# Wider normalisation groups and an eight-slot activation ring in phase one, with the last low-part subtractions of the A operand split, reordered and partly moved to the Pool engine

A Trainium2 kernel in raw Bass, reviewed for correctness before it was run.

## The reference

~~~python
import numpy as np
import jax
import jax.numpy as jnp
def _softmax(x, axis=-1):
    return jax.nn.softmax(x, axis=axis)
def _gelu(x):
    return jax.nn.gelu(x, approximate=True)
def _silu(x):
    return jax.nn.silu(x)
def _sigmoid(x):
    return jax.nn.sigmoid(x)
def _layernorm(x, axis=-1, eps=1e-05):
    m = jnp.mean(x, axis=axis, keepdims=True)
    v = jnp.var(x, axis=axis, keepdims=True)
    return (x - m) / jnp.sqrt(v + eps)
def _scatter_add(tgt, idx, src, axis=0):
    return tgt.at[idx].add(src)
def _segment_sum(src, seg, n):
    return jax.ops.segment_sum(src, seg, n)
kernel_name = 'mk_adj_preln_d1_adj_r2_5f6166'
def setup_inputs(seed: int=0):
    np.random.seed(seed)
    _w = jnp.asarray
    def _rec_inputs():
        import jax
        import jax.numpy as jnp
        _gk = jax.random.key(seed)
        x = 7.22e-05 + 1 * jax.random.normal(jax.random.fold_in(_gk, 1), (64, 128, 1024), jnp.float32)
        _a = jax.random.bernoulli(jax.random.fold_in(_gk, 2), 0.03125, (128, 128))
        _a = jnp.logical_or(_a, jnp.swapaxes(_a, -1, -2))
        _a = jnp.logical_or(_a, jnp.eye(128, dtype=bool))
        _af = _a.astype(jnp.float32)
        _af = _af * jax.random.uniform(jax.random.fold_in(_gk, 3), (128, 128), jnp.float32, 0.05, 0.27663)
        adj = _af
        return (x, adj)
    x, adj = _rec_inputs()
    def _L0_gnn_setup():
        import jax, jax.numpy as jnp
        import numpy as np
        N, B, T = (1024, 16, 128)
        key = jax.random.key(seed)
        k1, k2, k3, k4 = jax.random.split(key, 4)
        x = jax.random.normal(k1, (B, T, N), dtype=jnp.float32)
        weight = jax.random.normal(k2, (T, T), dtype=jnp.float32) * (1.0 / np.sqrt(T))
        bias = jax.random.normal(k3, (T,), dtype=jnp.float32) * 0.01
        u = jax.random.uniform(k4, (N * N, 2), dtype=jnp.float32, minval=1e-06, maxval=1.0 - 1e-06)
        gumbel = -jnp.log(-jnp.log(u))
        return {'x': x, 'weight': weight, 'bias': bias, 'gumbel': gumbel}
    _L0_gnn_all = _L0_gnn_setup()
    _L0_gnn_in = {k: v for k, v in _L0_gnn_all.items() if k in ('bias', 'gumbel')}
    del _L0_gnn_all
    return {'x': x, 'adj': adj, 'L0_gnn_bias': _L0_gnn_in['bias'], 'L0_gnn_gumbel': _L0_gnn_in['gumbel']}
def reference(x, adj, L0_gnn_bias, L0_gnn_gumbel):
    import jax
    import jax.numpy as jnp
    def _L0_gnn_ref(x, weight, bias, gumbel):
        import jax, jax.numpy as jnp
        import numpy as np
        N, B, T = (1024, 16, 128)
        xp = jnp.transpose(x, (2, 0, 1))
        n = xp.shape[0]
        xs = jax.lax.stop_gradient(xp)
        x_avg = xs.mean(axis=1)
        x_norm = x_avg / jnp.maximum(jnp.linalg.norm(x_avg, axis=-1, keepdims=True), 1e-12)
        sim = (x_norm @ x_norm.T + 1.0) * 0.5
        sim_flat = sim.reshape(-1)
        score0 = sim_flat + gumbel[:, 0]
        score1 = 1.0 - sim_flat + gumbel[:, 1]
        adj = (score0 > score1).astype(xp.dtype).reshape(n, n)
        adj_sym = jnp.clip(adj + adj.T, 0.0, 1.0)
        nmask = jnp.clip(adj_sym + jnp.eye(n, dtype=xp.dtype), 0.0, 1.0)
        common = nmask @ nmask.T
        max_common = common.max()
        valid = adj_sym * (common > 1.0).astype(xp.dtype) > 0
        struct = jnp.where(valid, common / max_common * common, 0.0)
        W = adj * struct
        deg = W.sum(axis=0)
        dinv = jnp.where(deg > 0, deg ** (-0.5), 0.0)
        Wn = dinv[:, None] * W * dinv[None, :]
        xw = jnp.einsum('nbt,to->nbo', xp, weight)
        out = jnp.einsum('sd,sbt->dbt', Wn, xw) + bias
        return jnp.transpose(out, (1, 2, 0))
    h = jnp.maximum(_layernorm(x, axis=-1), 0.0)
    x = x + _L0_gnn_ref(h, adj, L0_gnn_bias, L0_gnn_gumbel)
    return x
_drawn_inputs = setup_inputs
def setup_inputs(seed=0):
    import zlib
    import numpy as np
    out = dict(_drawn_inputs(seed))
    spreads = {}
    factors = {'L0_gnn_bias': 6.683, 'L0_gnn_gumbel': 5.902}
    for name, (base, spread) in spreads.items():
        noise = np.random.default_rng([zlib.crc32(name.encode()), seed]).standard_normal(out[name].shape)
        drawn = base * np.exp(spread * noise) if base else spread * noise
        out[name] = jnp.asarray(drawn.astype(out[name].dtype))
    for name, factor in factors.items():
        out[name] = (out[name] * factor).astype(out[name].dtype)
    return out
~~~

## The kernel before

This version passed the check below.

Parts that the change does not touch are left out, as marked.

~~~python
from contextlib import ExitStack
import concourse.bass as bass
from concourse import mybir
ALU = mybir.AluOpType
ACT = mybir.ActivationFunctionType
AX_X = mybir.AxisListType.X
F32 = mybir.dt.float32
F16 = mybir.dt.float16
BF16 = mybir.dt.bfloat16
P = 128
BODY1 = 16
KEPT = (0, 8)
POOL_SUMS = (0, 3, 6, 8, 12)
BODY = 8
RESIDENT = 0
GUMBEL_SLOTS = 7
EPS = 1e-5
NORM_MIN = 1e-12
TINY = 1e-30
COMMON_SCALE = 0.125
W_SCALE = 1024.0
Y_SCALE = 256.0
def gnn_kernel(nc, x, adj, bias, gumbel, out):
    B, T, N = x.shape
    C = N // P
    H = 512
    TRIPS1, TRIPS = B // BODY1, B // BODY
    HALF = BODY1 // 2
    PAIRS = BODY // 2
    HC = C // 2
    NP, NT, NK = len(POOL_SUMS), BODY1 - len(POOL_SUMS), len(KEPT)
    TENSOR_SUMS = tuple(j for j in range(BODY1) if j not in POOL_SUMS)
    assert T == P and N == 2 * H and B % BODY == B % BODY1 == 0 and NK * TRIPS1 == TRIPS and PAIRS % 2 == 0 and RESIDENT == 0
    gumbel_rows = gumbel.rearrange("(c p d) g -> c p (d g)", p=P, d=N)
    bias_col = bias.rearrange("(t o) -> t o", o=1)
    with ExitStack() as ctx:
        def sb(name, shape, dt=F32):
            return ctx.enter_context(nc.sbuf_tensor(name, shape, dt))
        def sem(name):
            return ctx.enter_context(nc.semaphore(name))
        xring = sb("xring", [P, BODY, N])
        hring = sb("hring", [P, 4, N])
        ybuf = sb("ybuf", [P, 7, N])
        zbuf = sb("zbuf", [P, 4, N])
        obuf = sb("obuf", [P, 4, N])
        a16 = sb("a16", [P, 2, 7, HC, H], F16)
        p5 = sb("p5", [P, H])
        xw_res = sb("xw_res", [P, TRIPS, N])
# ... lines 49 to 52 left out
        w = sb("w", [P, P])
        w_abs = sb("w_abs", [P, P])
        w_inv = sb("w_inv", [P, P])
        w_unit = sb("w_unit", [P, P])
        w16 = sb("w16", [P, 2, P], F16)
        w_sum = sb("w_sum", [P, 1])
        bias_sb = sb("bias_sb", [P, 1])
        stats = sb("stats", [P, 4, 12])
        moments = sb("moments", [P, BODY1, 2])
        var_eps = sb("var_eps", [P, 2])
        neg_mean = sb("neg_mean", [P, 2])
        eps = sb("eps", [P, 2])
        minus_one = sb("minus_one", [P, 2])
        neg_half = sb("neg_half", [P, C])
        rstd = sb("rstd", [P, B])
        nbias = sb("nbias", [P, B])
        norm2 = sb("norm2", [P, C])
        rnorm = sb("rnorm", [P, C])
        degree = sb("degree", [P, C])
        has_deg = sb("has_deg", [P, C])
        dinv_raw = sb("dinv_raw", [P, C])
        dinv = sb("dinv", [P, C])
# ... lines 75 to 78 left out
        top = sb("top", [1, 2])
        top_b = sb("top_b", [P, 2])
        small = sb("small", [P, 4])
        adjm = xring[:, 0:4, :].bitcast(BF16).rearrange("p a (b n) -> p (a b) n", b=2)
        nmask = xring[:, 4:8, :].bitcast(BF16).rearrange("p a (b n) -> p (a b) n", b=2)
        S, sq, diag, xn = (hring[:, k, :] for k in range(4))
        x1 = ([xring[:, k, :] for k in range(8)] + [ybuf[:, k, :] for k in range(7)] + [obuf[:, 0, :]])
        gum = a16[:, :, :, :, :].bitcast(F32).rearrange("p k m c n -> p (k m c n)").rearrange(
            "p (r n) -> p r n", r=GUMBEL_SLOTS)
        acc = zbuf[:, 0, :]
        sim_s = [ybuf[:, k, :] for k in (0, 1)]
        score0 = [ybuf[:, k, :] for k in (2, 3)]
        nscore1 = [ybuf[:, k, :] for k in (4, 5)]
        com2 = [ybuf[:, k, :] for k in range(4)]
        cmask = [ybuf[:, 4 + k // 2, :].bitcast(BF16)[:, k % 2 * N:(k % 2 + 1) * N] for k in range(4)]
        t32 = [obuf[:, k:k + 2, :].rearrange("p a (b n) -> p (a b) n", b=2) for k in (0, 2)]
        z = zbuf[:, :, :].rearrange("p a (b n) -> p (a b) n", b=2)
        y16 = ybuf[:, :, :].bitcast(F16).rearrange("p a n -> p (a n)").rearrange(
            "p (q k u n) -> p q k u n", q=2, k=2, u=7)
        h32 = hring[:, 2, :]
        diag_f = hring[:, 3, :]
        row_fb = hring[:, 3, :]
        h16 = [hring[:, k, :].bitcast(F16).rearrange("p (k n) -> p k n", k=2) for k in (0, 1)]
        o = [[obuf[:, 2 * q + b, :] for b in (0, 1)] for q in (0, 1)]
        ps = ctx.enter_context(nc.psum_tensor("ps", [P, 8, H], F32))
        pair = [ps[:, 2 * k:2 * k + 2, :].rearrange("p a n -> p (a n)") for k in range(4)]
# ... lines 105 to 117 left out
        s_consts = sem("consts_loaded")
        s_x1 = [sem(f"x1_loaded{j}") for j in range(BODY1)]
        s_gum = [sem(f"gumbel_loaded{k}") for k in range(C)]
        s_x2 = [sem(f"x2_loaded{j}") for j in range(BODY)]
# ... lines 122 to 157 left out
        s_t3 = sem("t3_ready")
        s_ahi = sem("a_high_ready")
        s_alo = sem("a_low_ready")
        s_dsum = sem("chunk_summed")
# ... lines 162 to 177 left out
        s_yhi = sem("y_high_ready")
        s_y = sem("y_ready")
        s_mm = sem("product_ready")
        s_v = sem("partial_sum_read")
        s_c = sem("block_read")
        s_c22 = sem("c22_ready")
        s_scaled = sem("result_scaled")
        s_out = sem("out_ready")
        block = ctx.enter_context(nc.Block())
        def a32(e):
            return hring[:, e, :] if e < 4 else zbuf[:, e - 4, :]
        CHUNKS = [c + HC * k for c in range(HC) for k in (0, 1)]
        LO, HI = slice(0, H), slice(H, N)
        GROUPS = ((0, 2), (2, 1), (3, 2), (5, 2))
        @block.sync
        def _(sp):
            for q in s_store:
                sp.sem_inc(q, 16)
            sp.dma_start(w[:], adj).then_inc(s_consts, 16)
            sp.dma_start(bias_sb[:], bias_col).then_inc(s_consts, 16)
            for j in range(BODY1):
                sp.dma_start(x1[j], x[j]).then_inc(s_x1[j], 16)
            with sp.Fori(1, TRIPS1) as i:
                for j in range(BODY1):
                    sp.wait_ge(s_h, BODY1 * (i - 1) + j + 1)
                    sp.dma_start(x1[j], x[BODY1 * i + j]).then_inc(s_x1[j], 16)
            for c in range(C):
                if c >= GUMBEL_SLOTS:
# ... lines 206 to 209 left out
            for j in (1, 2, 3, 0, 4, 5, 6, 7):
                sp.dma_start(xring[:, j, :], x[j]).then_inc(s_x2[j], 16)
            def store_and_reload(i, j, more):
                sp.wait_ge(s_out, BODY * i + j + 1)
                sp.dma_start(out[BODY * i + j], o[j // 2 % 2][j % 2]).then_inc(s_store[j % 4], 16)
                if more:
                    sp.dma_start(xring[:, j, :], x[BODY * (i + 1) + j]).then_inc(s_x2[j], 16)
            with sp.Fori(0, TRIPS - 1) as i:
                for j in range(BODY):
                    store_and_reload(i, j, True)
            for j in range(BODY):
                store_and_reload(TRIPS - 1, j, False)
            for q in s_store:
                sp.wait_ge(q, 16 * (B // 4 + 1))
        @block.gpsimd
        def _(pool):
            nc.gpsimd.memset(neg_half[:], -0.5).then_inc(s_pchain, 1)
            nc.gpsimd.memset(eps[:], EPS).then_inc(s_pchain, 1)
            nc.gpsimd.memset(minus_one[:], -1.0).then_inc(s_pchain, 1)
            nc.gpsimd.memset(acc, 0.0).then_inc(s_pchain, 1)
            nc.gpsimd.memset(ones[:], 1.0).then_inc(s_pchain, 1)
            pool.wait_ge(s_pchain, 5)
            nc.gpsimd.affine_select(out=ident[:], in_=ones[:], compare_op=ALU.is_equal, fill=0.0, base=0,
                                    pattern=[[-1, P]], channel_multiplier=1).then_inc(s_ident, 1)
            pool.wait_ge(s_ident, 1)
            nc.gpsimd.tensor_copy(ident16[:], ident[:]).then_inc(s_ident, 1)
            def norms(i, q):
                a = 2 * (q % HALF)
                done = 5 + 3 * (HALF * i + q)
                pool.wait_ge(s_mom, BODY1 * i + 2 * q + 2)
                nc.gpsimd.tensor_tensor(var_eps[:], moments[:, a:a + 2, 1], eps[:],
                                        ALU.add).then_inc(s_pchain, 1)
                nc.gpsimd.tensor_tensor(neg_mean[:], moments[:, a:a + 2, 0], minus_one[:],
                                        ALU.mult).then_inc(s_pchain, 1)
                pool.wait_ge(s_pchain, done + 2)
                r = rstd[:, bass.ds(BODY1 * i + 2 * q, 2)]
                nc.gpsimd.tensor_tensor(r, var_eps[:], neg_half[:, 0:2], ALU.pow).then_inc(s_pchain, 1)
                pool.wait_ge(s_pchain, done + 3)
                nc.gpsimd.tensor_tensor(nbias[:, bass.ds(BODY1 * i + 2 * q, 2)], neg_mean[:], r,
                                        ALU.mult).then_inc(s_norm, 1)
                pool.wait_ge(s_norm, HALF * (i + 1) + q + 1)
            def add(i, j):
                k = POOL_SUMS.index(j)
                pool.wait_ge(s_h, BODY1 * i + j + 1)
                pool.wait_ge(s_hpool, NP * (i + 1) + k)
                nc.gpsimd.tensor_tensor(acc, acc, hring[:, j % 4, :], ALU.add).then_inc(s_hpool, 1)
            pool.sem_inc(s_hpool, NP)
            pool.sem_inc(s_norm, HALF)
            def sums(i, more):
                for j in range(BODY1):
                    if j in POOL_SUMS:
                        add(i, j)
                    if j % 2 == 1 and (more or j // 2 + 2 < HALF):
                        norms(i, j // 2 + 2)
            norms(0, 0)
            norms(0, 1)
            with pool.Fori(0, TRIPS1 - 1) as i:
                sums(i, True)
            sums(TRIPS1 - 1, False)
            pool.wait_ge(s_n2s, 1)
            nc.gpsimd.tensor_tensor(rnorm[:], norm2[:], neg_half[:], ALU.pow).then_inc(s_rn, 1)
            for c in range(C):
                pool.wait_ge(s_sims, c + 1)
                pool.wait_ge(s_gum[c], 16)
                if c >= 2:
                    pool.wait_ge(s_adj, c - 1)
                nc.gpsimd.tensor_tensor(score0[c % 2], sim_s[c % 2],
                                        gum[:, c % GUMBEL_SLOTS, :].rearrange("p (d g) -> p g d", g=2)[:, 0, :],
                                        ALU.add).then_inc(s_sc0, 1)
            for e in range(C):
                c = e // 2
                if e < C - 1:
                    pool.wait_ge(s_cm, e + 1)
                    pool.wait_ge(s_com2, e + 1)
                    nc.gpsimd.tensor_tensor(a32(e), com2[e % 4], cmask[e % 4], ALU.mult).then_inc(s_a32, 1)
                if e % 2 == 1:
                    pool.wait_ge(s_a32, e + 1)
                    if c >= 2:
                        pool.wait_ge(s_alo, 3 * (c - 1))
                    nc.gpsimd.tensor_tensor(t32[c % 2][:, 2, :], a32(e)[:, HI], a32(e - 1)[:, HI],
                                            ALU.subtract).then_inc(s_t3, 1)
            pool.wait_ge(s_dchain, 4)
            nc.gpsimd.tensor_tensor(dinv_raw[:], degree[:], neg_half[:], ALU.pow).then_inc(s_pow, 1)
            with pool.Fori(0, TRIPS * PAIRS) as r:
                pool.wait_ge(s_z, 2 * r + 2)
                pool.wait_ge(s_y, 4 * r + 4)
                nc.gpsimd.tensor_tensor(z[:, 4, :], z[:, 0, :], z[:, 3, :], ALU.add).then_inc(s_zs, 1)
                pool.wait_ge(s_zs, 4 * r + 1)
                nc.gpsimd.tensor_tensor(z[:, 5, :], z[:, 4, :], z[:, 1, :], ALU.subtract).then_inc(s_zs, 1)
                nc.gpsimd.tensor_tensor(z[:, 6, :], z[:, 1, :], z[:, 0, :], ALU.subtract).then_inc(s_zs, 1)
                pool.wait_ge(s_zs, 4 * r + 2)
                nc.gpsimd.tensor_tensor(z[:, 7, :], z[:, 2, :], z[:, 5, :], ALU.subtract).then_inc(s_zs, 1)
        @block.scalar
        def _(act):
            def relu1(i, j):
                act.wait_ge(s_norm, HALF * (i + 1) + j // 2 + 1)
                last = (j + BODY1 - 4) % BODY1
                trip = i + 1 if j >= 4 else i
                if last in POOL_SUMS:
                    act.wait_ge(s_hpool, NP * trip + POOL_SUMS.index(last) + 1)
                else:
                    act.wait_ge(s_hpe, NT * trip + TENSOR_SUMS.index(last) + 1)
                t = BODY1 * i + j
                nc.scalar.activation(hring[:, j % 4, :], x1[j], ACT.Relu, bias=nbias[:, bass.ds(t, 1)],
                                     scale=rstd[:, bass.ds(t, 1)]).then_inc(s_h, 1)
            def keep(n):
                act.wait_ge(s_xw1, n + 1)
                nc.scalar.activation(xw_res[:, bass.ds(n, 1), :].rearrange("p a n -> p (a n)"),
                                     ps_xw1, ACT.Copy).then_inc(s_xw1used, 1)
            act.wait_ge(s_wchain, 5)
            nc.scalar.activation(w_unit[:], w_inv[:], ACT.Copy).then_inc(s_w, 1)
            act.sem_inc(s_xw1used, 1)
            with act.Fori(0, TRIPS1) as i:
                for j in range(BODY1):
                    relu1(i, j)
                    if j - 1 in KEPT:
                        keep(NK * i + KEPT.index(j - 1))
            for half, m in enumerate((LO, HI)):
                act.wait_ge(s_S, half + 1)
                nc.scalar.activation(sq[:, m], S[:, m], ACT.Square, scale=1.0 / B).then_inc(s_sq, 1)
            for c in range(C):
                act.wait_ge(s_sim, c + 1)
                if c >= 2:
                    act.wait_ge(s_sc0, c - 1)
                    act.wait_ge(s_sc1, c - 1)
                nc.scalar.activation(sim_s[c % 2], ps_sim[c % 2], ACT.Copy, bias=0.5,
                                     scale=0.5).then_inc(s_sims, 1)
            for c in range(0, C, 2):
# ... lines 338 to 340 left out
            def high_a(c):
                act.wait_ge(s_a32, 2 * c + 2)
                nc.scalar.activation(a16[:, 0, 0, c, :], a32(2 * c)[:, LO], ACT.Copy).then_inc(s_ahi, 1)
                nc.scalar.activation(a16[:, 0, 1:3, c, :], a32(2 * c + 1).rearrange("p (a n) -> p a n", a=2),
                                     ACT.Copy).then_inc(s_ahi, 1)
            def high_t(c):
                act.wait_ge(s_ts, 3 * (c + 1))
                act.wait_ge(s_t3, c + 1)
                nc.scalar.activation(a16[:, 0, 3:7, c, :], t32[c % 2], ACT.Copy).then_inc(s_ahi, 1)
            for e in range(C):
                act.wait_ge(s_com, e + 1)
# ... lines 352 to 360 left out
            def relu2(i, q, b):
# ... lines 362 to 371 left out
                bias, scale = nbias[:, bass.ds(t, 1)], rstd[:, bass.ds(t, 1)]
                nc.scalar.activation(h32, xring[:, j, :], ACT.Relu, bias=bias, scale=scale).then_inc(s_h32, 1)
                nc.scalar.activation(h16[b][:, 0, :], xring[:, j, :], ACT.Relu, bias=bias,
                                     scale=scale).then_inc(s_hhi, 1)
# ... lines 376 to 418 left out
            relu2(0, 0, 1)
            high_t(HC - 1)
            y_high(0, 0, 0)
            y_high(0, 0, 1)
# ... lines 423 to 426 left out
            with act.Fori(0, TRIPS - 1) as i:
                for q in range(PAIRS):
                    act_pair(i, q, True, True)
            for q in range(PAIRS):
                act_pair(TRIPS - 1, q, q + 1 < PAIRS, q + 2 < PAIRS)
        @block.tensor
        def _(pe):
            pe.sem_inc(s_hpe, NT)
            pe.sem_inc(s_mm, 14)
            pe.sem_inc(s_xw2, 2)
            pe.wait_ge(s_wabs, 1)
            pe.wait_ge(s_ident, 2)
            nc.tensor.matmul(ps_w[:, 0:P], ones[:], w_abs[:], start=True, stop=True)
            nc.tensor.matmul(ps_w[:, P:P + 1], w_abs[:], ones[:, 0:1], start=True, stop=True,
                             skip_group_check=True).then_inc(s_wsum, 1)
            for m in range(2):
                nc.tensor.matmul(ps_avg[:, m * H:m * H + P], zeros[:], ones[:], start=True, stop=True,
                                 skip_group_check=True)
            def bcast(dst, src, half):
                m = (LO, HI)[half]
                return nc.tensor.matmul(dst[:, m], ones[:], src[:, m], start=True, stop=True)
            pe.wait_ge(s_w, 1)
            with pe.Fori(0, TRIPS1) as i:
                for j in range(BODY1):
                    h = hring[:, j % 4, :]
                    if j in KEPT:
                        pe.wait_ge(s_h, BODY1 * i + j + 1)
                        pe.wait_ge(s_xw1used, NK * i + KEPT.index(j) + 1)
                        for c in range(C):
                            mm = nc.tensor.matmul(ps_xw1[:, c * P:(c + 1) * P], h[:, c * P:(c + 1) * P], w_unit[:],
                                                  start=True, stop=True, skip_group_check=True)
                        mm.then_inc(s_xw1, 1)
                    if j in TENSOR_SUMS:
                        pe.wait_ge(s_h, BODY1 * i + j + 1)
                        for m in range(2):
                            mm = nc.tensor.matmul(ps_avg[:, m * H:(m + 1) * H], ident[:], h[:, m * H:(m + 1) * H],
                                                  start=False, stop=True, skip_group_check=True)
                        mm.then_inc(s_hpe, 1)
            for c in range(C):
                pe.wait_ge(s_sq, c // HC + 1)
                mm = nc.tensor.matmul(ps_norm[:, c:c + 1], sq[:, c * P:(c + 1) * P], ones[:, 0:1],
                                      start=True, stop=True, skip_group_check=True)
            mm.then_inc(s_n2, 1)
            for half in (0, 1):
                pe.wait_ge(s_diag, half + 1)
                bcast(ps_bc, diag, half).then_inc(s_bc, 1)
            for c in range(C):
                if c >= 2:
                    pe.wait_ge(s_sims, c - 1)
                for m in range(2):
                    if c == 0:
                        pe.wait_ge(s_xn, m + 1)
                    mm = nc.tensor.matmul(ps_sim[c % 2][:, m * H:(m + 1) * H], xn[:, c * P:(c + 1) * P],
                                          xn[:, m * H:(m + 1) * H], start=True, stop=True)
                mm.then_inc(s_sim, 1)
            def sym_start(c):
                for m in (LO, HI):
                    nc.tensor.matmul(ps_sym[c % 4][:, m], ident16[:], adjm[:, c, m], start=True, stop=False,
                                     skip_group_check=True)
                nc.tensor.matmul(ps_sym[c % 4][:, c * P:(c + 1) * P], ident16[:], ident16[:],
# ... lines 487 to 518 left out
            def spread(n):
                pe.wait_ge(s_top, n + 1)
                nc.tensor.matmul(ps_top[:, P:P + 1], ones[0:1, :], top[:, n:n + 1], start=True, stop=True,
                                 skip_group_check=True).then_inc(s_topb, 1)
            pe.wait_ge(s_mask[1], 3)
            for e, c in enumerate(CHUNKS):
# ... lines 525 to 590 left out
            with pe.Fori(0, TRIPS - 1) as i:
                for q in range(PAIRS):
                    pe_pair(i, q, True)
            for q in range(PAIRS):
                pe_pair(TRIPS - 1, q, q + 1 < PAIRS)
        @block.vector
        def _(dve):
            dve.sem_inc(s_c, 6)
            dve.sem_inc(s_y, 4)
            dve.sem_inc(s_hlo, 1)
            dve.sem_inc(s_c22, 1)
            nc.vector.memset(zeros[:], 0.0).then_inc(s_wchain, 1)
            dve.wait_ge(s_consts, 32)
# ... lines 604 to 609 left out
            nc.vector.reciprocal(w_unit[:], w_inv[:]).then_inc(s_wchain, 1)
            dve.wait_ge(s_wchain, 4)
            nc.vector.scalar_tensor_tensor(out=w_inv[:], in0=w_unit[:], scalar=W_SCALE, in1=w[:], op0=ALU.mult,
                                           op1=ALU.mult).then_inc(s_wchain, 1)
            dve.wait_ge(s_wchain, 5)
            nc.vector.tensor_copy(w16[:, 0, :], w_inv[:]).then_inc(s_wchain, 1)
            dve.wait_ge(s_wchain, 6)
            nc.vector.tensor_tensor(w16[:, 1, :], w_inv[:], w16[:, 0, :], ALU.subtract).then_inc(s_wchain, 1)
            with dve.Fori(0, TRIPS1) as i:
                for q in range(HALF):
                    for j in (2 * q, 2 * q + 1):
                        dve.wait_ge(s_x1[j], 16 * (i + 1))
                        for m in range(2):
                            nc.vector.bn_stats(stats[:, j % 4, 6 * m:6 * m + 6],
                                               x1[j][:, m * H:(m + 1) * H]).then_inc(s_bn, 1)
                    dve.wait_ge(s_norm, HALF * i + q + 1)
                    dve.wait_ge(s_bn, 4 * (HALF * i + q) + 4)
                    dve.sem_inc(s_bnseen, 1)
                    for j in (2 * q, 2 * q + 1):
                        nc.vector.bn_aggr(moments[:, j, :], stats[:, j % 4, :]).then_inc(s_mom, 1)
            dve.wait_ge(s_hpe, NT * (TRIPS1 + 1))
            dve.wait_ge(s_hpool, NP * (TRIPS1 + 1))
            for m in (LO, HI):
                nc.vector.tensor_tensor(S[:, m], ps_avg[:, m], acc[:, m], ALU.add).then_inc(s_S, 1)
            dve.wait_ge(s_n2, 1)
            nc.vector.tensor_scalar(norm2[:], ps_norm, NORM_MIN ** 2, None, ALU.max).then_inc(s_n2s, 1)
            def diagonal(dst, col, factor, half):
                cs = slice(half * HC, (half + 1) * HC)
                return nc.vector.scalar_tensor_tensor(
                    out=dst.rearrange("p (c n) -> p c n", c=C)[:, cs], in0=ident[:].unsqueeze(1).broadcast_to([P, HC, P]),
                    scalar=factor, in1=col[:, cs].unsqueeze(2).broadcast_to([P, HC, P]), op0=ALU.mult, op1=ALU.mult)
            dve.wait_ge(s_rn, 1)
            for half in (0, 1):
                diagonal(diag, rnorm, 1.0 / B, half).then_inc(s_diag, 1)
            for half, m in enumerate((LO, HI)):
                dve.wait_ge(s_bc, half + 1)
                dve.wait_ge(s_S, half + 1)
                nc.vector.tensor_tensor(xn[:, m], S[:, m], ps_bc[:, m], ALU.mult).then_inc(s_xn, 1)
            for c in range(C):
# ... lines 649 to 652 left out
                nc.vector.scalar_tensor_tensor(out=nscore1[c % 2], in0=sim_s[c % 2], scalar=1.0,
                                               in1=gum[:, c % GUMBEL_SLOTS, :].rearrange("p (d g) -> p g d", g=2)[:, 1, :],
                                               op0=ALU.subtract, op1=ALU.subtract).then_inc(s_sc1, 1)
                dve.wait_ge(s_sc1, c + 1)
                dve.wait_ge(s_sc0, c + 1)
                nc.vector.scalar_tensor_tensor(out=adjm[:, c, :], in0=nscore1[c % 2], scalar=-1.0, in1=score0[c % 2],
                                               op0=ALU.mult, op1=ALU.is_lt).then_inc(s_adj, 1)
            for c in range(1, C, 2):
                dve.wait_ge(s_sym, c + 1)
                nc.vector.tensor_scalar(nmask[:, c, :], ps_sym[c % 4], 1.0, 0.0, ALU.min, ALU.add,
                                        accum_out=row_count[:, c:c + 1]).then_inc(s_mask[1], 1)
            for k in (0, 1):
# ... lines 665 to 669 left out
            def ts(c):
                t = t32[c % 2]
                dve.wait_ge(s_a32, 2 * c + 2)
                if c >= 2:
                    dve.wait_ge(s_alo, 3 * (c - 1))
                a11, a12, a21, a22 = (a32(2 * c + k)[:, m] for k in (0, 1) for m in (LO, HI))
                nc.vector.tensor_tensor(t[:, 0, :], a12, a11, ALU.subtract).then_inc(s_ts, 1)
                dve.wait_ge(s_ts, 3 * c + 1)
                nc.vector.tensor_tensor(t[:, 1, :], a22, t[:, 0, :], ALU.subtract).then_inc(s_ts, 1)
                dve.wait_ge(s_ts, 3 * c + 2)
                nc.vector.tensor_tensor(t[:, 3, :], a21, t[:, 1, :], ALU.subtract).then_inc(s_ts, 1)
            def low_a(c):
                dve.wait_ge(s_ahi, 3 * c + 1)
                nc.vector.tensor_tensor(a16[:, 1, 0, c, :], a32(2 * c)[:, LO], a16[:, 0, 0, c, :],
                                        ALU.subtract).then_inc(s_alo, 1)
                dve.wait_ge(s_ahi, 3 * c + 2)
                nc.vector.tensor_tensor(a16[:, 1, 1:3, c, :], a32(2 * c + 1).rearrange("p (a n) -> p a n", a=2),
                                        a16[:, 0, 1:3, c, :], ALU.subtract).then_inc(s_alo, 1)
            def low_t(c):
                dve.wait_ge(s_ahi, 3 * c + 3)
                nc.vector.tensor_tensor(a16[:, 1, 3:7, c, :], t32[c % 2], a16[:, 0, 3:7, c, :],
                                        ALU.subtract).then_inc(s_alo, 1)
            def h_low(i, q, b):
                i, q = i + q // PAIRS, q % PAIRS
                j = 2 * q + b
                if j == RESIDENT:
                    return
                n = (BODY - 1) * i + j - 1
                dve.wait_ge(s_h32, n + 1)
                dve.wait_ge(s_hhi, n + 1)
                nc.vector.tensor_tensor(h16[b][:, 1, :], h32, h16[b][:, 0, :], ALU.subtract).then_inc(s_hlo, 1)
            for e, c in enumerate(CHUNKS):
                dve.wait_ge(s_com2, e + 1)
# ... lines 703 to 708 left out
                if e == 1:
                    dve.wait_ge(s_topb, 1)
                    nc.vector.tensor_copy(top_b[:, 0:1], ps_top[:, P:P + 1]).then_inc(s_dchain, 1)
                    dve.wait_ge(s_dchain, 1)
                    nc.vector.reciprocal(small[:, 0:1], top_b[:, 0:1]).then_inc(s_dchain, 1)
                    dve.wait_ge(s_dchain, 2)
                    nc.vector.tensor_scalar(small[:, 1:2], small[:, 0:1], COMMON_SCALE ** -2, None,
                                            ALU.mult).then_inc(s_dchain, 1)
                if e >= 2 and e % 2 == 0:
                    ts(e // 2 - 1)
                if e >= 3 and e % 2 == 1 and e < C - 1:
                    low_a(e // 2 - 1)
                    low_t(e // 2 - 1)
            dve.wait_ge(s_a32, C - 1)
            dve.wait_ge(s_cm, C)
            nc.vector.tensor_tensor(a32(C - 1), com2[(C - 1) % 4], cmask[(C - 1) % 4],
                                    ALU.mult).then_inc(s_a32, 1)
            low_a(HC - 2)
            low_t(HC - 2)
            dve.wait_ge(s_dchain, 3)
            dve.wait_ge(s_dsum, C)
            nc.vector.tensor_scalar(degree[:], ps_deg, small[:, 1:2], TINY, ALU.mult, ALU.max).then_inc(s_dchain, 1)
            nc.vector.tensor_scalar(has_deg[:], ps_deg, 0.0, None, ALU.is_gt).then_inc(s_dchain, 1)
            ts(HC - 1)
            dve.wait_ge(s_pow, 1)
            dve.wait_ge(s_dchain, 5)
            nc.vector.tensor_tensor(dinv[:], dinv_raw[:], has_deg[:], ALU.mult).then_inc(s_dchain, 1)
            dve.wait_ge(s_dchain, 6)
            nc.vector.tensor_reduce(col2[:, 1:2], dinv[:], AX_X, ALU.max).then_inc(s_colmax, 1)
            top_of(1)
            low_a(HC - 1)
            h_low(0, 0, 1)
            dve.wait_ge(s_topb, 2)
            nc.vector.tensor_scalar(top_b[:, 1:2], ps_top[:, P:P + 1], TINY, None, ALU.max).then_inc(s_dchain, 1)
            dve.wait_ge(s_dchain, 7)
            nc.vector.reciprocal(small[:, 2:3], top_b[:, 1:2]).then_inc(s_dchain, 1)
            dve.wait_ge(s_dchain, 8)
            nc.vector.tensor_scalar(u[:], dinv[:], small[:, 2:3], Y_SCALE / W_SCALE, ALU.mult, ALU.mult).then_inc(s_u, 1)
            nc.vector.tensor_scalar(small[:, 3:4], top_b[:, 1:2], small[:, 1:2], 1.0 / Y_SCALE,
                                    ALU.mult, ALU.mult).then_inc(s_dchain, 1)
            dve.wait_ge(s_dchain, 9)
            nc.vector.tensor_scalar(row_f[:], dinv[:], small[:, 3:4], None, ALU.mult).then_inc(s_dchain, 1)
            dve.wait_ge(s_u, 1)
            def z_of(i, q, b):
                i, q = i + q // PAIRS, q % PAIRS
                j, r = 2 * q + b, PAIRS * i + q
                if b == 0:
                    dve.wait_ge(s_y, 4 * r + 4)
                if j == RESIDENT:
                    src = xw_res[:, bass.ds(i, 1), :].rearrange("p a (m c t) -> p (a m) c t", m=2, c=HC)
                else:
                    dve.wait_ge(s_xw2, (BODY - 1) * i + j + 2)
                    src = ps_xw2.rearrange("p (m c t) -> p m c t", m=2, c=HC)
                dst = z[:, 1:3, :] if b == 0 else z[:, 0:4:3, :]
                nc.vector.tensor_tensor(dst.rearrange("p m (c t) -> p m c t", c=HC), src,
                                        u[:].rearrange("p (m c) -> p m c", m=2).unsqueeze(3).broadcast_to(
                                            [P, 2, HC, P]), ALU.mult).then_inc(s_z, 1)
            def y_low(i, q, g):
                i, q = i + q // PAIRS, q % PAIRS
                dve.wait_ge(s_yhi, 4 * (PAIRS * i + q) + g + 1)
                a, n = GROUPS[g]
                nc.vector.tensor_tensor(y16[:, q % 2, 1, a:a + n, :], z[:, a + 1:a + 1 + n, :],
                                        y16[:, q % 2, 0, a:a + n, :], ALU.subtract).then_inc(s_y, 1)
            def scale(dst, src, cols):
                return nc.vector.scalar_tensor_tensor(out=dst, in0=src, scalar=w_sum[:, 0:1], in1=row_fb[:, cols],
                                                      op0=ALU.mult, op1=ALU.mult)
            def finish(i, q, b):
                j, ob = 2 * q + b, o[q % 2][b]
                dve.wait_ge(s_x2[j], 16 * (i + 1))
                nc.vector.scalar_tensor_tensor(out=ob, in0=ob, scalar=bias_sb[:, 0:1], in1=xring[:, j, :],
                                               op0=ALU.add, op1=ALU.add).then_inc(s_out, 1)
            def dve_pair(i, q, ahead1, ahead2):
                r = PAIRS * i + q
                o0, o1 = o[q % 2]
                if ahead1:
                    z_of(i, q + 1, 0)
                if ahead1:
                    y_low(i, q + 1, 0)
                if ahead2:
                    h_low(i, q + 2, 0)
                if ahead1:
                    z_of(i, q + 1, 1)
                    y_low(i, q + 1, 1)
                dve.wait_ge(s_mm, 14 + 7 * r + 4)
                dve.wait_ge(s_v, 4 * r + 3)
                nc.vector.tensor_tensor(o0[:, HI], ps_d[q % 2], o0[:, HI], ALU.add).then_inc(s_c, 1)
                if ahead2:
                    h_low(i, q + 2, 1)
                if ahead1:
                    y_low(i, q + 1, 2)
                dve.wait_ge(s_v, 4 * r + 4)
                nc.vector.tensor_tensor(o1[:, HI], o1[:, HI], p5[:], ALU.add).then_inc(s_c22, 1)
                dve.wait_ge(s_c22, r + 2)
                scale(o1[:, HI], o1[:, HI], HI).then_inc(s_scaled, 1)
                dve.wait_ge(s_mm, 14 + 7 * r + 6)
                nc.vector.tensor_tensor(o0[:, LO], ps_a[q % 2], o0[:, LO], ALU.add).then_inc(s_c, 1)
                if ahead1:
                    y_low(i, q + 1, 3)
                dve.wait_ge(s_c, 6 + 3 * r + 2)
                scale(o0, o0, slice(0, N)).then_inc(s_scaled, 1)
                dve.wait_ge(s_scaled, 2 * r + 2)
                finish(i, q, 0)
                dve.wait_ge(s_mm, 14 + 7 * r + 7)
                scale(o1[:, LO], ps_b[q % 2], LO).then_inc(s_c, 1)
                dve.wait_ge(s_c, 6 + 3 * r + 3)
                finish(i, q, 1)
            z_of(0, 0, 0)
            dve.wait_ge(s_dchain, 10)
            for half in (0, 1):
                diagonal(diag_f, row_f, 1.0, half).then_inc(s_diagf, 1)
            y_low(0, 0, 0)
            z_of(0, 0, 1)
            low_t(HC - 1)
            dve.wait_ge(s_rowp, 2)
            nc.vector.tensor_copy(row_fb, ps_rowf).then_inc(s_rowf, 1)
            dve.wait_ge(s_rowf, 1)
            y_low(0, 0, 1)
            h_low(0, 1, 0)
            y_low(0, 0, 2)
            y_low(0, 0, 3)
            h_low(0, 1, 1)
            with dve.Fori(0, TRIPS - 1) as i:
                for q in range(PAIRS):
                    dve_pair(i, q, True, True)
            for q in range(PAIRS):
                dve_pair(TRIPS - 1, q, q + 1 < PAIRS, q + 2 < PAIRS)
_INS = ["x", "adj", "L0_gnn_bias", "L0_gnn_gumbel"]
_OUTS = [((64, 128, 1024), "float32")]
def kernel(**inputs):
# ... lines 838 to 843 left out
    for name in _INS:
        a = _np.ascontiguousarray(inputs[name])
        arrays[f"in_{name}_dram"] = a
        args.append(nc.dram_tensor(f"in_{name}_dram", a.shape, _mybir.dt.from_np(a.dtype), kind="ExternalInput").ap())
    for i, (shape, dtype) in enumerate(_OUTS):
        dt = _mybir.dt.from_np(_np.dtype(dtype))
        args.append(nc.dram_tensor(f"out_{i}_dram", shape, dt, kind="ExternalOutput").ap())
    gnn_kernel(nc, *args)
    r = _run(nc, [arrays], core_ids=[0])
    got = tuple(r.results[0][f"out_{i}_dram"] for i in range(len(_OUTS)))
    return got[0]
~~~

## The change

The change loosens the phase-one pipeline. Row statistics are normalised in groups of two or four, the rectified activations rotate through eight buffers instead of four, and Pool takes six of the sixteen sums per trip. At the start of phase two it shortens the Vector engine's critical path. The last two `low_t` subtractions go to Pool, and `low_a` is split so that only the part the first product needs is done before the first `y_low`.

~~~diff
--- before.py
+++ after.py
@@ -9,9 +9,10 @@
 BF16 = mybir.dt.bfloat16
 P = 128
 BODY1 = 16
 KEPT = (0, 8)
-POOL_SUMS = (0, 3, 6, 8, 12)
+POOL_SUMS = (0, 2, 5, 8, 10, 12)
+NORM_GROUPS = ((0, 2), (2, 2), (4, 4), (8, 4), (12, 2), (14, 2))
 BODY = 8
 RESIDENT = 0
 GUMBEL_SLOTS = 7
 EPS = 1e-5
@@ -24,9 +25,9 @@
     B, T, N = x.shape
     C = N // P
     H = 512
     TRIPS1, TRIPS = B // BODY1, B // BODY
-    HALF = BODY1 // 2
+    NG, HS = len(NORM_GROUPS), 8
     PAIRS = BODY // 2
     HC = C // 2
     NP, NT, NK = len(POOL_SUMS), BODY1 - len(POOL_SUMS), len(KEPT)
     TENSOR_SUMS = tuple(j for j in range(BODY1) if j not in POOL_SUMS)
@@ -58,12 +59,12 @@
         w_sum = sb("w_sum", [P, 1])
         bias_sb = sb("bias_sb", [P, 1])
         stats = sb("stats", [P, 4, 12])
         moments = sb("moments", [P, BODY1, 2])
-        var_eps = sb("var_eps", [P, 2])
-        neg_mean = sb("neg_mean", [P, 2])
-        eps = sb("eps", [P, 2])
-        minus_one = sb("minus_one", [P, 2])
+        var_eps = sb("var_eps", [P, 4])
+        neg_mean = sb("neg_mean", [P, 4])
+        eps = sb("eps", [P, 4])
+        minus_one = sb("minus_one", [P, 4])
         neg_half = sb("neg_half", [P, C])
         rstd = sb("rstd", [P, B])
         nbias = sb("nbias", [P, B])
         norm2 = sb("norm2", [P, C])
@@ -84,8 +85,9 @@
         S, sq, diag, xn = (hring[:, k, :] for k in range(4))
         x1 = ([xring[:, k, :] for k in range(8)] + [ybuf[:, k, :] for k in range(7)] + [obuf[:, 0, :]])
         gum = a16[:, :, :, :, :].bitcast(F32).rearrange("p k m c n -> p (k m c n)").rearrange(
             "p (r n) -> p r n", r=GUMBEL_SLOTS)
+        h1 = [hring[:, k, :] for k in range(4)] + [zbuf[:, k, :] for k in (1, 2, 3)] + [obuf[:, 1, :]]
         acc = zbuf[:, 0, :]
         sim_s = [ybuf[:, k, :] for k in (0, 1)]
         score0 = [ybuf[:, k, :] for k in (2, 3)]
         nscore1 = [ybuf[:, k, :] for k in (4, 5)]
@@ -183,8 +185,10 @@
         s_c22 = sem("c22_ready")
         s_scaled = sem("result_scaled")
         s_out = sem("out_ready")
         block = ctx.enter_context(nc.Block())
+        def norm_group(j):
+            return [a + n > j for a, n in NORM_GROUPS].index(True)
         def a32(e):
             return hring[:, e, :] if e < 4 else zbuf[:, e - 4, :]
         CHUNKS = [c + HC * k for c in range(HC) for k in (0, 1)]
         LO, HI = slice(0, H), slice(H, N)
@@ -232,38 +236,39 @@
             nc.gpsimd.affine_select(out=ident[:], in_=ones[:], compare_op=ALU.is_equal, fill=0.0, base=0,
                                     pattern=[[-1, P]], channel_multiplier=1).then_inc(s_ident, 1)
             pool.wait_ge(s_ident, 1)
             nc.gpsimd.tensor_copy(ident16[:], ident[:]).then_inc(s_ident, 1)
-            def norms(i, q):
-                a = 2 * (q % HALF)
-                done = 5 + 3 * (HALF * i + q)
-                pool.wait_ge(s_mom, BODY1 * i + 2 * q + 2)
-                nc.gpsimd.tensor_tensor(var_eps[:], moments[:, a:a + 2, 1], eps[:],
+            def norms(i, g):
+                i, g = i + g // NG, g % NG
+                a, n = NORM_GROUPS[g]
+                done = 5 + 3 * (NG * i + g)
+                pool.wait_ge(s_mom, BODY1 * i + a + n)
+                nc.gpsimd.tensor_tensor(var_eps[:, 0:n], moments[:, a:a + n, 1], eps[:, 0:n],
                                         ALU.add).then_inc(s_pchain, 1)
-                nc.gpsimd.tensor_tensor(neg_mean[:], moments[:, a:a + 2, 0], minus_one[:],
+                nc.gpsimd.tensor_tensor(neg_mean[:, 0:n], moments[:, a:a + n, 0], minus_one[:, 0:n],
                                         ALU.mult).then_inc(s_pchain, 1)
                 pool.wait_ge(s_pchain, done + 2)
-                r = rstd[:, bass.ds(BODY1 * i + 2 * q, 2)]
-                nc.gpsimd.tensor_tensor(r, var_eps[:], neg_half[:, 0:2], ALU.pow).then_inc(s_pchain, 1)
+                r = rstd[:, bass.ds(BODY1 * i + a, n)]
+                nc.gpsimd.tensor_tensor(r, var_eps[:, 0:n], neg_half[:, 0:n], ALU.pow).then_inc(s_pchain, 1)
                 pool.wait_ge(s_pchain, done + 3)
-                nc.gpsimd.tensor_tensor(nbias[:, bass.ds(BODY1 * i + 2 * q, 2)], neg_mean[:], r,
+                nc.gpsimd.tensor_tensor(nbias[:, bass.ds(BODY1 * i + a, n)], neg_mean[:, 0:n], r,
                                         ALU.mult).then_inc(s_norm, 1)
-                pool.wait_ge(s_norm, HALF * (i + 1) + q + 1)
+                pool.wait_ge(s_norm, NG * (i + 1) + g + 1)
             def add(i, j):
                 k = POOL_SUMS.index(j)
                 pool.wait_ge(s_h, BODY1 * i + j + 1)
                 pool.wait_ge(s_hpool, NP * (i + 1) + k)
-                nc.gpsimd.tensor_tensor(acc, acc, hring[:, j % 4, :], ALU.add).then_inc(s_hpool, 1)
+                nc.gpsimd.tensor_tensor(acc, acc, h1[j % HS], ALU.add).then_inc(s_hpool, 1)
             pool.sem_inc(s_hpool, NP)
-            pool.sem_inc(s_norm, HALF)
+            pool.sem_inc(s_norm, NG)
             def sums(i, more):
-                for j in range(BODY1):
-                    if j in POOL_SUMS:
-                        add(i, j)
-                    if j % 2 == 1 and (more or j // 2 + 2 < HALF):
-                        norms(i, j // 2 + 2)
+                for g, (a, n) in enumerate(NORM_GROUPS):
+                    if more or g + 1 < NG:
+                        norms(i, g + 1)
+                    for j in range(a, a + n):
+                        if j in POOL_SUMS:
+                            add(i, j)
             norms(0, 0)
-            norms(0, 1)
             with pool.Fori(0, TRIPS1 - 1) as i:
                 sums(i, True)
             sums(TRIPS1 - 1, False)
             pool.wait_ge(s_n2s, 1)
@@ -289,8 +294,11 @@
                     nc.gpsimd.tensor_tensor(t32[c % 2][:, 2, :], a32(e)[:, HI], a32(e - 1)[:, HI],
                                             ALU.subtract).then_inc(s_t3, 1)
             pool.wait_ge(s_dchain, 4)
             nc.gpsimd.tensor_tensor(dinv_raw[:], degree[:], neg_half[:], ALU.pow).then_inc(s_pow, 1)
+            for c in (HC - 2, HC - 1):
+                pool.wait_ge(s_ahi, 3 * c + 3)
+                nc.gpsimd.tensor_tensor(a16[:, 1, 3:7, c, :], t32[c % 2], a16[:, 0, 3:7, c, :], ALU.subtract)
             with pool.Fori(0, TRIPS * PAIRS) as r:
                 pool.wait_ge(s_z, 2 * r + 2)
                 pool.wait_ge(s_y, 4 * r + 4)
                 nc.gpsimd.tensor_tensor(z[:, 4, :], z[:, 0, :], z[:, 3, :], ALU.add).then_inc(s_zs, 1)
@@ -301,17 +309,17 @@
                 nc.gpsimd.tensor_tensor(z[:, 7, :], z[:, 2, :], z[:, 5, :], ALU.subtract).then_inc(s_zs, 1)
         @block.scalar
         def _(act):
             def relu1(i, j):
-                act.wait_ge(s_norm, HALF * (i + 1) + j // 2 + 1)
-                last = (j + BODY1 - 4) % BODY1
-                trip = i + 1 if j >= 4 else i
+                act.wait_ge(s_norm, NG * (i + 1) + norm_group(j) + 1)
+                last = (j + BODY1 - HS) % BODY1
+                trip = i + 1 if j >= HS else i
                 if last in POOL_SUMS:
                     act.wait_ge(s_hpool, NP * trip + POOL_SUMS.index(last) + 1)
                 else:
                     act.wait_ge(s_hpe, NT * trip + TENSOR_SUMS.index(last) + 1)
                 t = BODY1 * i + j
-                nc.scalar.activation(hring[:, j % 4, :], x1[j], ACT.Relu, bias=nbias[:, bass.ds(t, 1)],
+                nc.scalar.activation(h1[j % HS], x1[j], ACT.Relu, bias=nbias[:, bass.ds(t, 1)],
                                      scale=rstd[:, bass.ds(t, 1)]).then_inc(s_h, 1)
             def keep(n):
                 act.wait_ge(s_xw1, n + 1)
                 nc.scalar.activation(xw_res[:, bass.ds(n, 1), :].rearrange("p a n -> p (a n)"),
@@ -447,9 +455,9 @@
                 return nc.tensor.matmul(dst[:, m], ones[:], src[:, m], start=True, stop=True)
             pe.wait_ge(s_w, 1)
             with pe.Fori(0, TRIPS1) as i:
                 for j in range(BODY1):
-                    h = hring[:, j % 4, :]
+                    h = h1[j % HS]
                     if j in KEPT:
                         pe.wait_ge(s_h, BODY1 * i + j + 1)
                         pe.wait_ge(s_xw1used, NK * i + KEPT.index(j) + 1)
                         for c in range(C):
@@ -615,16 +623,16 @@
             nc.vector.tensor_copy(w16[:, 0, :], w_inv[:]).then_inc(s_wchain, 1)
             dve.wait_ge(s_wchain, 6)
             nc.vector.tensor_tensor(w16[:, 1, :], w_inv[:], w16[:, 0, :], ALU.subtract).then_inc(s_wchain, 1)
             with dve.Fori(0, TRIPS1) as i:
-                for q in range(HALF):
+                for q in range(BODY1 // 2):
                     for j in (2 * q, 2 * q + 1):
                         dve.wait_ge(s_x1[j], 16 * (i + 1))
                         for m in range(2):
                             nc.vector.bn_stats(stats[:, j % 4, 6 * m:6 * m + 6],
                                                x1[j][:, m * H:(m + 1) * H]).then_inc(s_bn, 1)
-                    dve.wait_ge(s_norm, HALF * i + q + 1)
-                    dve.wait_ge(s_bn, 4 * (HALF * i + q) + 4)
+                    dve.wait_ge(s_norm, NG * i + norm_group(2 * q) + 1)
+                    dve.wait_ge(s_bn, 2 * (BODY1 * i + 2 * q) + 4)
                     dve.sem_inc(s_bnseen, 1)
                     for j in (2 * q, 2 * q + 1):
                         nc.vector.bn_aggr(moments[:, j, :], stats[:, j % 4, :]).then_inc(s_mom, 1)
             dve.wait_ge(s_hpe, NT * (TRIPS1 + 1))
@@ -677,12 +685,13 @@
                 dve.wait_ge(s_ts, 3 * c + 1)
                 nc.vector.tensor_tensor(t[:, 1, :], a22, t[:, 0, :], ALU.subtract).then_inc(s_ts, 1)
                 dve.wait_ge(s_ts, 3 * c + 2)
                 nc.vector.tensor_tensor(t[:, 3, :], a21, t[:, 1, :], ALU.subtract).then_inc(s_ts, 1)
-            def low_a(c):
+            def low_a11(c):
                 dve.wait_ge(s_ahi, 3 * c + 1)
                 nc.vector.tensor_tensor(a16[:, 1, 0, c, :], a32(2 * c)[:, LO], a16[:, 0, 0, c, :],
                                         ALU.subtract).then_inc(s_alo, 1)
+            def low_a2(c):
                 dve.wait_ge(s_ahi, 3 * c + 2)
                 nc.vector.tensor_tensor(a16[:, 1, 1:3, c, :], a32(2 * c + 1).rearrange("p (a n) -> p a n", a=2),
                                         a16[:, 0, 1:3, c, :], ALU.subtract).then_inc(s_alo, 1)
             def low_t(c):
@@ -716,16 +725,17 @@
                                             ALU.mult).then_inc(s_dchain, 1)
                 if e >= 2 and e % 2 == 0:
                     ts(e // 2 - 1)
                 if e >= 3 and e % 2 == 1 and e < C - 1:
-                    low_a(e // 2 - 1)
+                    low_a11(e // 2 - 1)
+                    low_a2(e // 2 - 1)
                     low_t(e // 2 - 1)
             dve.wait_ge(s_a32, C - 1)
             dve.wait_ge(s_cm, C)
             nc.vector.tensor_tensor(a32(C - 1), com2[(C - 1) % 4], cmask[(C - 1) % 4],
                                     ALU.mult).then_inc(s_a32, 1)
-            low_a(HC - 2)
-            low_t(HC - 2)
+            low_a11(HC - 2)
+            low_a2(HC - 2)
             dve.wait_ge(s_dchain, 3)
             dve.wait_ge(s_dsum, C)
             nc.vector.tensor_scalar(degree[:], ps_deg, small[:, 1:2], TINY, ALU.mult, ALU.max).then_inc(s_dchain, 1)
             nc.vector.tensor_scalar(has_deg[:], ps_deg, 0.0, None, ALU.is_gt).then_inc(s_dchain, 1)
@@ -735,9 +745,8 @@
             nc.vector.tensor_tensor(dinv[:], dinv_raw[:], has_deg[:], ALU.mult).then_inc(s_dchain, 1)
             dve.wait_ge(s_dchain, 6)
             nc.vector.tensor_reduce(col2[:, 1:2], dinv[:], AX_X, ALU.max).then_inc(s_colmax, 1)
             top_of(1)
-            low_a(HC - 1)
             h_low(0, 0, 1)
             dve.wait_ge(s_topb, 2)
             nc.vector.tensor_scalar(top_b[:, 1:2], ps_top[:, P:P + 1], TINY, None, ALU.max).then_inc(s_dchain, 1)
             dve.wait_ge(s_dchain, 7)
@@ -812,14 +821,15 @@
                 scale(o1[:, LO], ps_b[q % 2], LO).then_inc(s_c, 1)
                 dve.wait_ge(s_c, 6 + 3 * r + 3)
                 finish(i, q, 1)
             z_of(0, 0, 0)
+            low_a11(HC - 1)
+            y_low(0, 0, 0)
+            z_of(0, 0, 1)
             dve.wait_ge(s_dchain, 10)
             for half in (0, 1):
                 diagonal(diag_f, row_f, 1.0, half).then_inc(s_diagf, 1)
-            y_low(0, 0, 0)
-            z_of(0, 0, 1)
-            low_t(HC - 1)
+            low_a2(HC - 1)
             dve.wait_ge(s_rowp, 2)
             nc.vector.tensor_copy(row_fb, ps_rowf).then_inc(s_rowf, 1)
             dve.wait_ge(s_rowf, 1)
             y_low(0, 0, 1)
~~~

## The check

The check is the build for the chip, then a run in the instruction-level simulator with its race detector on. The run must end, and the outputs must be finite and agree with the reference within bounds. The ways it can end:

A. it passes
B. a data race: two accesses to the same memory (SBUF, PSUM or DRAM) that nothing orders, a PSUM bank conflict among them
C. a semaphore race: a wait that different increments can meet, or an increment or clear that is not ordered with a wait and can change what the wait sees
D. deadlock or hang: instructions wait on each other for ever, whether the build finds the cycle, the simulator stops, or the run times out
E. NaN or inf turns up in an output or on the way
F. wrong values: finite, but they differ from the reference by more than the check allows
G. a read of memory that was never written or still holds another tile's data, or an access out of bounds
H. the build refuses the kernel: no space, an operand or instruction that the hardware rules do not allow, or a check of the builder such as low-precision accumulation
I. the chip stops the program with an error

## The review, before the run

**Phase-one counts.** `norms` adds three to `s_pchain` per group, and `done = 5 + 3 * (NG * i + g)` matches because groups run strictly in order, with `norms(i, NG)` folding to `(i+1, 0)`. Group g of trip i brings `s_norm` to `NG*(i+1)+g+1`, which is what `relu1` awaits. The DVE waits for `NG*i + norm_group(2*q) + 1`, the previous trip's reader of `moments`. The initial six covers trip 0. `2 * (BODY1 * i + 2 * q) + 4` equals the old `s_bn` count. Safe.

**Eight-slot ring.** Slot j is next written at j+8. `last = (j + BODY1 - HS) % BODY1` with `trip = i + 1 if j >= HS else i` gives the right `s_hpool`/`s_hpe` value for NP=6, NT=10. The kept items j=0 and 8 are also read by PE, and `keep` waits on `s_xw1` at j=1 and 9, before slot 0 is reused. The new slots `zbuf[1..3]` and `obuf[1]` are free in phase one. They are reused only after the DVE has awaited the full `s_hpe` and `s_hpool`. Safe.

**Deadlock in phase one.** `norms(i, g)` needs only bn results whose x tiles were released by trip i-1. `norms(i+1, 0)` needs only `relu1(i, 0..1)`. No cycle.

**Pool `low_t` for chunks 2 and 3.** It has no increment, so `s_alo` ends at 10 instead of 12. The visible waits need at most 6. A wait for 12 in the PE lines not shown would hang. The intended order appears to be Pool program order, then `s_zs`, y_high, y_low, `s_y` and PE. The visible consumers fit a product order in which t-products follow the groups built from z4..z7. The same chain should put the read of `t32` before ACT refills `obuf`. This is plausible, but it rests on lines not shown.

**The moved `low_a2(HC - 1)`: least trusted.** Here `a32(e)` is `zbuf[:, e - 4, :]`, so `low_a2(3)` reads `a32(7)` = `zbuf[:, 3, :]`. `z` views the same buffer as eight half rows, so `zbuf[3]` is `z[:, 6, :]` and `z[:, 7, :]`.

Pool's loop writes exactly those: `z[:, 6, :], z[:, 1, :], z[:, 0, :]` and then `z[:, 7, :]`. For r=0 its cross-engine gates are `pool.wait_ge(s_z, 2)` and `pool.wait_ge(s_y, 4)`. The second is met by the DVE's initial `dve.sem_inc(s_y, 4)`. The first is met when `z_of(0, 0, 1)` finishes.

Before the change, the whole of `low_a(HC - 1)` preceded both `z_of` calls, so `s_z` = 2 implied that the read was over. The new DVE order is `z_of(0,0,0)`, `low_a11`, `y_low(0,0,0)`, `z_of(0,0,1)`, two `diagonal` calls, then `low_a2(HC - 1)`. `s_z` reaches 2 with `low_a2` still three instructions away.

`low_a11(3)` reads `a32(6)[:, LO]`, which is z4, and still precedes the second `s_z` increment, so it is covered. `low_a2(3)` is not. Pool's other waits are `s_ahi` from ACT, for which ACT needs no `low_a2(3)`, and its own `s_zs`. None is fed by `low_a2`.

The Trainium skill (Trainium Architecture — The Big Picture) says engines run their own streams and are ordered only by semaphores. The two 2048-element `low_t` subtractions might delay Pool past the DVE read, but that is timing, not ordering. If Pool wins, the low part of A blocks 1 and 2 for chunk 3 is computed from z values. This is an unordered DVE read against a Pool write over all of `zbuf[3]`.

**Other uses.** `z_of` overwrites z0..z3, that is `a32(4)` and `a32(5)`, whose `low_a` reads come earlier on the same engine, with the DVE's wait on its own later increments (`dve.wait_ge(s_dchain, 5)`) in between. `diag_f` overwrites `a32(3)`, consumed long before. Shapes and dtypes of the split calls are unchanged. Numerics are the same arithmetic.

Chances: A 6%, B 82%, C 2%, D 6%, E 0.5%, F 2%, G 0.5%, H 0.5%, I 0.5%.

Forecast: B

## The result

The version failed with a data race.

~~~text
RaceCondition: Single-core race (core 0)
WRITE(zbuf) without proper synchronization with prior op READ(zbuf) which is DVE instruction #279, but this WRITE is only synchronized with DVE instructions through #276.
Prior Instruction I-3659 : DVE TensorTensor wait:S[a_high_ready]>=11 out=[dt.float16@a16_set+17920:[[28672, 128], [2048, 2], [1, 512]]] in=[dt.float32@zbuf_set+3072:[[4096, 128], [1, 1024]], dt.float16@a16_set+3584:[[28672, 128], [2048, 2], [1, 512]]] op=AluOpType.subtract  update:S[a_low_ready]++1
Current Instruction I-792 :  PL TensorTensor out=[dt.float32@zbuf_set+3072:[[4096, 128], [1, 512]]] in=[dt.float32@zbuf_set+512:[[4096, 128], [1, 512]], dt.float32@zbuf_set:[[4096, 128], [1, 512]]] op=AluOpType.subtract  update:S[z_sums_ready]++1
~~~

## The repair

A later version passed the same check. Against the failing version:

~~~diff
--- before.py
+++ after.py
@@ -183,19 +183,19 @@
         s_v = sem("partial_sum_read")
         s_c = sem("block_read")
         s_c22 = sem("c22_ready")
         s_scaled = sem("result_scaled")
         s_out = sem("out_ready")
         block = ctx.enter_context(nc.Block())
         def norm_group(j):
             return [a + n > j for a, n in NORM_GROUPS].index(True)
         def a32(e):
-            return hring[:, e, :] if e < 4 else zbuf[:, e - 4, :]
+            return (hring[:, e, :] if e < 4 else zbuf[:, e - 4, :] if e < C - 1 else ybuf[:, 6, :])
         CHUNKS = [c + HC * k for c in range(HC) for k in (0, 1)]
         LO, HI = slice(0, H), slice(H, N)
         GROUPS = ((0, 2), (2, 1), (3, 2), (5, 2))
         @block.sync
         def _(sp):
             for q in s_store:
                 sp.sem_inc(q, 16)
             sp.dma_start(w[:], adj).then_inc(s_consts, 16)
             sp.dma_start(bias_sb[:], bias_col).then_inc(s_consts, 16)
~~~

## Why

**The fault.** The change split `low_a` and moved its second half, `low_a2(HC - 1)`, to a point after `z_of(0, 0, 1)` and both `diagonal` calls. Its source is still `a32(7)`, which `return hring[:, e, :] if e < 4 else zbuf[:, e - 4, :]` places in `zbuf[:, 3, :]`. `z` views the same buffer as eight rows of 512, so `zbuf[:, 3, :]` is `z[:, 6, :]` and `z[:, 7, :]`. Pool writes both rows in its phase-two loop.

**Matching the message.** The prior read waits on `a_high_ready` for 11, which is `3 * c + 2` with c = 3. Its output offset 17920 is 14336 + 2048 + 1536, that is `a16[:, 1, 1:3, 3, :]`. It reads 1024 elements from `zbuf` offset 3072. This is `low_a2(3)`.

The write covers 512 elements at offset 3072 and takes its inputs from offsets 512 and 0. This is `z[:, 6, :] = z[:, 1, :] - z[:, 0, :]`.

**What orders them.** On Pool's first trip (r = 0) the loop opens with `pool.wait_ge(s_z, 2 * r + 2)` and `pool.wait_ge(s_y, 4 * r + 4)`. The second is met at once by `dve.sem_inc(s_y, 4)`. The first is met when `z_of(0, 0, 1)` completes. After it the DVE issues two `diagonal` instructions and then `low_a2(3)`, three places later.

The message has the same spacing: the write is ordered after DVE instruction #276 and the read is #279. That fits #276 being `z_of(0, 0, 1)`. Pool's other waits after its `dinv_raw` power do not help: `s_zs` is its own semaphore, and `s_ahi` comes from ACT, which orders ACT before each of the two engines but not the two against each other.

In the earlier version the whole `low_a(HC - 1)` stood before `h_low(0, 0, 1)` and both `z_of` calls. `s_z` reaching 2 therefore implied that the read was done. The overlap was already there; DVE program order covered it, and the move took that away.

**The repair.** The one changed line sends `a32(C - 1)` to `ybuf[:, 6, :]`. `low_a2(3)` then no longer reads bytes that Pool's `z` rows cover. That removes the conflict itself rather than hiding it, and the later version passed the same check.

The new place is free by the visible code. `com2` uses `ybuf` rows 0 to 3 and `cmask` rows 4 and 5. Row 6 was `x1[14]` in phase one. Row 6 is next used as `y16[:, 1, 1, 3:7, :]`, since its fp16 offset 12288 is 7168 + 3584 + 3 * 512. The first visible writer of it is `y_low(0, 1, 2)`, on the DVE and after `low_a2(3)`, with `dve.wait_ge(s_rowf, 1)` between them, which a later DVE instruction's increment meets.

**Unrelated lines.** The repair leaves alone the norm groups, the eight-slot `h1` ring, Pool's uncounted `low_t` subtractions and the early `low_a11(HC - 1)`, and the check passed with them. `low_a11(3)` reads `z[:, 4, :]` but precedes `z_of(0, 0, 1)`, so `s_z` covers it.

**Not settled.** The detector reports missing order. Nothing shown says what the outputs would have been. Moving `low_a2(HC - 1)` back before `z_of(0, 0, 1)` should also restore the order; not run.

## On a chip

It could do harm: by the Trainium skill (Trainium Architecture — The Big Picture) engines run independent streams and are ordered only by semaphores. If Pool's writes of `z[:, 6, :]` and `z[:, 7, :]` land first, the low half of A blocks 1 and 2 for chunk 3 is formed from z values, giving wrong results with nothing in the code to report it. Whether Pool would win on hardware is not shown, since it first does two 2048-element subtractions.

## The review in hindsight

The review was right in both letter and place. The deciding step was to expand two names for one buffer: "`zbuf[3]` is `z[:, 6, :]` and `z[:, 7, :]`", set against `a32(7)` as the source of the moved `low_a2(HC - 1)`.

It then put numbers on Pool's gates for r = 0. It saw that `pool.wait_ge(s_y, 4)` is met by the initial `dve.sem_inc(s_y, 4)`, and it placed the read "three instructions away" from the second `s_z` increment. The tool's #276 and #279 show the same distance.

It also separated `low_a11(3)`, which the same increment still covers, from `low_a2(3)`, which it does not. It refused to take Pool's two preceding subtractions as ordering: "that is timing, not ordering". Its doubts about a hang from the missing `s_alo` increments stayed low, and the repaired version, which still lacks them, passed. No real flaw shows in the argument.

## What to carry to other kernels

When an instruction is moved later on its engine, list every semaphore increment it used to precede, and ask which other engine relied on that increment to know the instruction was done. Expand all views of the buffers it reads, because the next writer may use another name for the same bytes. Check the first loop trip with real counts: a wait that a start-up `sem_inc` satisfies orders nothing that comes after that increment, and slow work ahead of a write on the other engine is not an ordering either.
